# A change to a kernel

A Trainium2 kernel in raw Bass. Each change is traced through the code before it is run; then its result is given, and at the end why.

## The inputs

From the reference program:

~~~python
kernel_name = 'mk_seq_postln_d1_jaxref_r8_b9e803'
~~~

The reference program's inputs, by name, type and shape:

~~~text
L0_attn_input_embeds: bfloat16 [4, 1024, 128]
L0_attn_Wq: bfloat16 [1024, 128]
L0_attn_bq: bfloat16 [1024]
L0_attn_Wk: bfloat16 [1024, 128]
L0_attn_bk: bfloat16 [1024]
L0_attn_Wv: bfloat16 [1024, 128]
L0_attn_bv: bfloat16 [1024]
L0_attn_Wo: bfloat16 [128, 1024]
L0_attn_bo: bfloat16 [128]
L0_ffn_w12: float32 [8, 256, 128]
L0_ffn_w3: float32 [8, 128, 128]
L0_ffn_shared_w1: float32 [512, 128]
L0_ffn_shared_w2: float32 [512, 128]
L0_ffn_shared_w3: float32 [128, 512]
L0_ffn_router_w: float32 [8, 128]
L0_ffn_expert_bias: float32 [8]
~~~

## The kernel

This version passes the check below. Parts that the changes do not touch are left out, as marked.

~~~python
from contextlib import ExitStack
import numpy as np
import concourse.bass as bass
from concourse import mybir
F32 = mybir.dt.float32
F32R = mybir.dt.float32r
BF16 = mybir.dt.bfloat16
ALU = mybir.AluOpType
ACT = mybir.ActivationFunctionType
AX = mybir.AxisListType
P = 128
NB, S, D = 4, 1024, 128
NH, DH = 16, 64
PAIRS = NH // 2
NT = NB * S // P
KT = S // P
NE, FH = 8, 128
NSH = 4
NBLK = NE + NSH
GT = 4
NG = NT // GT
EPS = 1e-5
SCALE = DH ** -0.5
BODIES = NB * PAIRS // 2
LEAD = 12
PBUF = 8
HALF = 512
PRO_EVACS = 11
CHAIN = NE + 3
BODY_EVACS = 16
EVAC_AT = 0
PV_AT = {5: (0, 1), 6: (2, 3), 7: (4, 5)}
PV_LATE = {0: (6,), 1: (7,)}
ODD = ({0: ("q", 0), 2: ("q", 1), 4: ("k", 0), 6: ("k", 1), 10: ("m", 0)}, {2: ("v", 0), 4: ("v", 1), 10: ("m", 0)})
V_SLOT = 1
SC = 1
ORDER = ((1, 0, 2), (1, 0, 2))
def odd_products(t, last):
    kept = {kind: True for kind in "qkvm"}
    if last:
        kept["q"] = kept["k"] = False
        if t >= V_SLOT + 2 - 0 or t == 2:
            kept["v"] = False
        if t == 3:
            kept["v"] = kept["m"] = False
    return {s: x for s, x in ODD[t % 2].items() if kept[x[0]]}
def is_static(x):
    return isinstance(x, int)
def build(nc, a, out):
    ctx = ExitStack()
    with ctx:
        def sb(name, shape, dt):
            return ctx.enter_context(nc.sbuf_tensor(name, shape, dt))
        def sem(name):
            return ctx.enter_context(nc.semaphore(name))
        ARENA = NT * NH * DH
# ... lines 57 to 63 left out
        x1 = xT[:].rearrange("p (t d) -> p t d", t=NT)
        xtok = sb("xtok", [P, NT, D], BF16)
        wqkv = sb("wqkv", [P, 3, NH * DH], BF16)
        wq, wk, wv = (wqkv[:, k, :] for k in range(3))
        bq = sb("bq", [P, PAIRS], BF16)
        bk = sb("bk", [P, PAIRS], BF16)
        bqf = sb("bqf", [P, PAIRS], F32)
        bkf = sb("bkf", [P, PAIRS], F32)
        bv = sb("bv", [1, NH * DH], BF16)
        bo = sb("bo", [1, D], BF16)
        wo = sb("wo", [P, PAIRS, D], BF16)
        w3 = wqkv[:].rearrange("p a n -> p (a n)").bitcast(F32).rearrange("p (b d) -> p b d", b=NBLK)
        w_hi = sb("w_hi", [P, 2 * NBLK, FH], F32R)
        w_lo = sb("w_lo", [P, 2 * NBLK, FH], F32R)
        rw = sb("rw", [P, 3, NE], BF16)
        rw_rest = sb("rw_rest", [P, 2, NE], F32)
        ebias = sb("ebias", [P, NE], F32)
        earlier = sb("earlier", [P, NE, NE], F32)
        cos = sb("cos", [P, S], BF16)
        sin = sb("sin", [P, S], BF16)
        ident = sb("ident", [P, P], BF16)
        ones = sb("ones", [1, P], BF16)
        eps = sb("eps", [P, GT], F32)
        power = sb("power", [P, GT], F32)
        qk_aug = sb("qk_aug", [P, 2, 2, 2, S], BF16)
        q_aug, k_aug = qk_aug[:, :, :, 0, :], qk_aug[:, :, :, 1, :]
        qk_raw = sb("qk_raw", [P, 2, S], BF16)
        qk_swap = sb("qk_swap", [P, 2, S], BF16)
        qk_cos = sb("qk_cos", [P, 2, S], BF16)
        qk_rope = sb("qk_rope", [P, 2, S], BF16)
# ... lines 94 to 99 left out
        recip = sb("recip", [P, 2, KT], F32)
        aug_f = qk_aug[:].rearrange("p a b k s -> p (a b k s)").bitcast(F32)
        raw_w = sb("raw_w", [P, 2 * NBLK, FH], F32)
        sum1 = sb("sum1", [P, GT, D], F32)
        attn_tr = qk_raw
        stat = sb("stat", [P, GT, 6], F32)
        spacer = sb("spacer", [P, 1], F32)
        mv = sb("mv", [P, GT, 2], F32)
        var = sb("var", [P, GT], F32)
        rstd = sb("rstd", [P, GT], F32)
        shift = sb("shift", [P, GT], F32)
        x1T = sb("x1T", [P, NB * S], F32R)
        x1Tb = qk_cos[:].rearrange("p a s -> p (a s)")
        sig, sel, rank, gate = (
            qk_rope[:].rearrange("p a s -> p (a s)").bitcast(F32)[:, NT * NE * k:NT * NE * (k + 1)]
            .rearrange("p (t e) -> p t e", t=NT) for k in range(4))
        above = aug_f[:, 0:NT * NE * NE].rearrange("p (t e f) -> p t e f", t=NT, e=NE)
        equal = aug_f[:, NT * NE * NE:2 * NT * NE * NE].rearrange("p (t e f) -> p t e f", t=NT, e=NE)
        silu = prob[:].rearrange("p a s -> p (a s)").bitcast(F32)[:, 0:1024].rearrange("p (a s) -> p a s", a=2)
        acc = sb("acc", [P, 2, D], F32)
        pS = ctx.enter_context(nc.psum_tensor("pS", [P, 2, 512], F32))
        pY = ctx.enter_context(nc.psum_tensor("pY", [P, 2, 512], F32))
        ring = ctx.enter_context(nc.psum_tensor("ring", [P, 2, 1024], F32))
        odd = pY[:, 1, :]
        o_view = pY[:, 0, 0:4 * (DH + 1)].rearrange("p (q c) -> p q c", q=4)
        odd_m = pY[0:2 * KT, 1, 0:P // 2].bitcast(BF16)
        ld_qk = sem("ld_qk")
        ld_v = sem("ld_v")
        ld_rope = sem("ld_rope")
        ld_w = sem("ld_w")
        ld_b = sem("ld_b")
        ld_w3 = sem("ld_w3")
        ld_id = sem("ld_id")
        aug_zero = sem("aug_zero")
        memz = [sem("zeros_even"), sem("zeros_odd")]
        consts = sem("consts")
        bias_f = sem("bias_f")
        score_full = sem("score_full")
# ... lines 138 to 145 left out
        scaled = sem("scaled")
# ... lines 147 to 156 left out
        w_split = sem("w_split")
        r_split = sem("r_split")
        tr_full = sem("tr_full")
        tr_done = sem("tr_done")
        y_full = sem("y_full")
        sum1_done = sem("sum1_done")
# ... lines 163 to 173 left out
        rt = sem("rt")
# ... lines 175 to 182 left out
        BLOCKS = [(0, 64), (32, 96)]
        MROW = [32, 0]
        ZROW = 34
        @block.sync
        def _(sp):
# ... lines 188 to 191 left out
            sp.dma_start(wk, a["wkT"]).then_inc(ld_qk, 16)
            sp.dma_start(cos[:], a["cos"]).then_inc(ld_rope, 16)
            sp.dma_start(sin[:], a["sin"]).then_inc(ld_rope, 16)
            sp.dma_start(wv, a["wvT"]).then_inc(ld_v, 16)
            sp.dma_start(bv[:], a["bv"]).then_inc(ld_v, 16)
            sp.dma_start(ident[:], a["ident"]).then_inc(ld_id, 16)
            def swap():
                for r in range(2):
                    sp.dma_start(qk_swap[64 * r:64 * r + 64, :, :],
                                 qk_raw[64 - 64 * r:128 - 64 * r, :, :]).then_inc(swap_in, 16)
            def spread(par, old=True):
                for h in range(2):
                    for b in BLOCKS[h]:
                        sp.dma_start(qk_aug[b:b + 32, par, h, :, :],
                                     qk_rope[b:b + 32, :, :]).then_inc(aug_in, 16)
                if old:
                    for h in range(2):
                        sp.dma_start(q_aug[MROW[h]:MROW[h] + 2, par, h, :],
                                     k_aug[ZROW:ZROW + 2, par, 0, :]).then_inc(aug_in, 16)
            def maxima(par, h):
                sp.dma_start(q_aug[MROW[h]:MROW[h] + 2, par, h, :], nmax_t[:]).then_inc(mrow_in, 16)
# ... lines 213 to 215 left out
            sp.wait_ge(rope0, 8)
            spread(0, old=False)
            sp.dma_start(xT[:, S:], a["xT"][:, S:]).then_inc(ld_qk, 16)
            sp.wait_ge(bias_done, 2)
            swap()
            sp.wait_ge(misc_done, PRO_EVACS)
            maxima(0, 0)
            sp.dma_start(xtok[:], a["xtok"]).then_inc(ld_b, 16)
            sp.dma_start(bo[:], a["bo"]).then_inc(ld_b, 16)
            sp.dma_start(wo[:], a["woT"]).then_inc(ld_b, 16)
            sp.dma_start(raw_w[:], a["w_upT"]).then_inc(ld_w, 16)
            sp.dma_start(raw_rw[:], a["rwT"]).then_inc(ld_b, 16)
            sp.dma_start(ebias[:], a["ebias"]).then_inc(ld_b, 16)
            sp.dma_start(earlier[:], a["earlier"]).then_inc(ld_b, 16)
            def body(j, last=False):
                evacs = j * BODY_EVACS + PRO_EVACS
                for t in range(4):
                    g = j * 4 + t
                    n = j * 2 + t // 2
                    order = sorted(odd_products(t, last).items())
                    if t % 2 == 0 and not (last and t == 2):
                        if not (is_static(j) and j == 0 and t == 0):
                            sp.wait_ge(st_full, g * 16)
                        sp.wait_ge(rope_done, n * 2 + 2)
                        spread((t // 2 + 1) % 2)
                    for i, (_, (kind, _)) in enumerate(order):
                        if kind == "m":
                            sp.wait_ge(misc_done, evacs + i + 1)
                            maxima(((t + 1) % 4) // 2, (t + 1) % 2)
                    evacs = evacs + len(order)
                    if t % 2 == 0 and not last:
                        sp.wait_ge(bias_done, n * 2 + 4)
                        swap()
# ... lines 249 to 260 left out
        def _(pe):
            def score_mm(r, par, h, q, half):
                mm = pe.matmul(ring[:, r, half * 512:half * 512 + 512], q_aug[:, par, h, q * P:q * P + P],
                               k_aug[:, par, h, half * 512:half * 512 + 512], start=True, stop=True)
                if half:
                    mm.then_inc(score_full, 1)
            def qk_mm(kind, half, n_b, n_p):
                w = wq if kind == "q" else wk
                pe.matmul(odd, w[:, bass.ts(n_p, P)], xT[:, bass.ds(n_b * S + half * 512, 512)],
                          start=True, stop=True).then_inc(misc_full, 1)
            def v_mm(half, n_b, n_p):
                for k in range(4):
                    o = pY[:, 1, k * P:k * P + P]
                    pe.matmul(o, xT[:, bass.ds(n_b * S + half * 512 + k * P, P)], wv[:, bass.ts(n_p, P)],
                              start=True, stop=False, skip_group_check=True)
                    mm = pe.matmul(o, ones[:], bv[:, bass.ts(n_p, P)], start=False, stop=True,
                                   skip_group_check=True)
                mm.then_inc(misc_full, 1)
            def max_tr(head_par):
                pe.transpose(odd_m, nmax_hl[:, head_par, :], ident[:]).then_inc(misc_full, 1)
            def pv_mm(par, h, qh, kt):
                for q in range(4):
                    mm = pe.matmul(o_view[:, q, :], prob[:, kt, q * P:q * P + P], vt[:, par, kt, h, :],
                                   start=(kt == 0 and q == 0), stop=(kt == KT - 1), skip_group_check=True)
                mm.then_inc(pv_done, 1)
            pe.wait_ge(ld_qk, 80)
            qk_mm("q", 0, 0, 0)
# ... lines 288 to 309 left out
            pe.wait_ge(ld_qk, 96)
            def body(j, last=False):
                evacs = j * BODY_EVACS + PRO_EVACS
                for t in range(4):
                    g = j * 4 + t
                    par, h = t // 2, t % 2
                    extra = odd_products(t, last)
                    for s in range(16):
                        qh, kt = s // 8, s % 8
                        e = g * 16 + s
                        begin = is_static(j) and j == 0 and t == 0
                        if s == 0:
                            pe.wait_ge(mrow_in, g * 16 + 16)
                        if not (begin and s < 2):
                            pe.wait_ge(exp_done, e - 1)
                        pe.matmul(pS[:, s % 2, :], k_aug[:, par, h, kt * P:kt * P + P],
                                  q_aug[:, par, h, qh * HALF:qh * HALF + HALF],
                                  start=True, stop=True).then_inc(st_full, 1)
                        def scores():
                            m = 8 * t + s // 2 + LEAD
                            if s % 2 == SC and not (last and m >= 32):
                                t1 = (m // 8) % 4
                                if t1 % 2 == 0 and m % 8 == 0:
                                    pe.wait_ge(aug_in, (j * 2 + t // 2) * 96 + 160)
                                pe.wait_ge(max_done, j * 32 + m - 1)
                                for half in range(2):
                                    score_mm(m % 2, t1 // 2, t1 % 2, m % 8, half)
                        def products():
                            if not (begin and qh == 0):
                                tp = (t - 1) % 4 if qh == 0 else t
                                for k in PV_LATE.get(kt, ()):
                                    pv_mm(tp // 2, tp % 2, 1 - qh, k)
                            for k in PV_AT.get(kt, ()):
                                if k == 0 and not (begin and qh == 0):
                                    pe.wait_ge(out_copied, g * 2 + qh)
                                pv_mm(par, h, qh, k)
                        def odd_product():
                            nonlocal evacs
                            if s in extra:
                                kind, half = extra[s]
                                if kind == "m":
                                    pe.wait_ge(hl_done, g + 2)
                                pe.wait_ge(misc_done, evacs)
                                evacs = evacs + 1
                                if kind == "m":
                                    max_tr((t + 1) % 2)
                                elif kind == "v":
                                    if t < 2:
                                        v_mm(half, j // 4, j % 4 * 2 + 1)
                                    else:
                                        v_mm(half, (j + 1) // 4, (j + 1) % 4 * 2)
                                else:
                                    qk_mm(kind, half, (j + 1) // 4, (j + 1) % 4 * 2 + t // 2)
                        for step in ORDER[s % 2]:
                            (scores, products, odd_product)[step]()
                if last:
                    for i, late in sorted(PV_LATE.items()):
                        pe.wait_ge(exp_done, g * 16 + 15 + i)
                        for k in late:
                            pv_mm(1, 1, 1, k)
            body(0)
            with pe.Fori(1, BODIES - 1) as j:
                body(j)
            body(BODIES - 1, True)
            pe.wait_ge(scaled, NB * NH)
            pe.wait_ge(ld_b, 96)
            def b1_tr(T, r):
                for c in range(PAIRS):
                    mm = pe.matmul(ring[:, r, c * P:c * P + P], attn_t[:, T, c * P:c * P + P], ident[:],
                                   start=True, stop=True, skip_group_check=True)
                mm.then_inc(tr_full, 1)
            def b1_proj(T, r):
                for c in range(PAIRS):
                    pe.matmul(pY[:, r, 0:D], attn_tr[:, r, c * P:c * P + P], wo[:, c, :],
                              start=(c == 0), stop=False)
                pe.matmul(pY[:, r, 0:D], ones[:], bo[:], start=False, stop=True).then_inc(y_full, 1)
            pe.wait_ge(max_done, NB * NH * KT)
            pe.wait_ge(misc_done, (BODIES - 1) * BODY_EVACS + PRO_EVACS + 5)
            b1_tr(0, 0)
            def x1_tr():
                for u in range(GT):
                    mm = pe.matmul(pS[:, 0, u * P:u * P + P], x1[:, x1_at[0] * GT + u, :], ident[:],
                                   start=True, stop=True, skip_group_check=True)
                mm.then_inc(x1t_full, 1)
            x1_at = [0]
            def router(G):
                pe.wait_ge(x1t_b, G + 1)
                for u in range(GT):
                    for part in range(3):
                        mm = pe.matmul(pS[:, 1, bass.ds((G * GT + u) * NE, NE)],
                                       x1Tb[:, u * P:u * P + P], rw[:, part, :],
                                       start=(part == 0), stop=(part == 2), skip_group_check=True)
                mm.then_inc(logit_full, 1)
            def b1_group(G, last=False):
                begin = is_static(G) and G == 0
                for u in range(GT):
                    T = G * GT + u
                    if not (last and u == GT - 1):
                        if not (begin and u == 0):
                            pe.wait_ge(tr_done, T)
                        b1_tr(T + 1, (u + 1) % 2)
                    if u == 0 and not (is_static(G) and G < 2):
                        router(G - 2)
                    if u == 2 and not begin:
                        pe.wait_ge(x1_done, G)
                        x1_at[0] = G - 1
                        x1_tr()
                    pe.wait_ge(tr_done, T + 1)
                    if not (begin and u < 2):
                        pe.wait_ge(sum1_done, T - 1)
                    b1_proj(T, u % 2)
            pe.wait_ge(r_split, 5)
            b1_group(0)
            b1_group(1)
            with pe.Fori(2, NG - 1) as G:
                b1_group(G)
            b1_group(NG - 1, True)
            router(NG - 2)
            pe.wait_ge(x1_done, NG)
            x1_at[0] = NG - 1
            x1_tr()
            router(NG - 1)
            pe.wait_ge(w_split, 2)
            pe.wait_ge(ld_w3, 16)
            pe.wait_ge(x1t_r, NG)
            pe.wait_ge(x1t_b, NG)
            pe.wait_ge(eneg_done, 1)
            pe.wait_ge(sum1_done, NT)
            Y = [pY[:, 0, :], pY[:, 1, :], ring[:, 1, 512:1024]]
            H = [(pS[:, 0, :], pS[:, 1, :]), (ring[:, 0, 0:512], ring[:, 0, 512:1024])]
            def ffn_up(G, c, first):
                i = G * NBLK + c
                for k in range(2):
                    if not (first and c < 2):
                        pe.wait_ge((silu_done, hid_done)[k], i - 1)
                    b = 2 * c + k
                    for part in range(2):
                        mm = pe.matmul(H[c % 2][k], (w_hi, w_lo)[part][:, b, :], x1T[:, bass.ts(G, 512)],
                                       start=(part == 0), stop=(part == 1))
                mm.then_inc(h_full, 1)
            def ffn_down(G, c, gp, first):
                u, part = c // 3, c % 3
                if not (first and u == 0):
                    pe.wait_ge(ac, (G * GT + u - 1) * CHAIN + (4, 8, 9)[part])
                for b in range(4):
                    blk = part * 4 + b
                    o = Y[part][:, b * D:b * D + D] if part < 2 else Y[2][:, 0:D]
                    mm = pe.matmul(o, hid[:, gp, blk, u * P:u * P + P], w3[:, blk, :],
                                   start=(part < 2 or b == 0), stop=(part < 2 or b == 3),
                                   skip_group_check=True)
                mm.then_inc(yp_full, 1)
            def ffn_group(G, gp, first=False, second=False):
                for c in range(NBLK):
                    ffn_up(G, c, first)
                    if not first:
                        if c == 0:
                            pe.wait_ge(hid_done, G * NBLK)
                        ffn_down(G - 1, c, 1 - gp, second)
            ffn_group(0, 0, True)
            ffn_group(1, 1, False, True)
            with pe.Fori(1, NG // 2) as i:
                ffn_group(i * 2, 0)
                ffn_group(i * 2 + 1, 1)
            pe.wait_ge(hid_done, NG * NBLK)
            for c in range(NBLK):
                ffn_down(NG - 1, c, 1, False)
        @block.vector
        def _(dve):
            def aug_ones(h):
                dve.memset(k_aug[MROW[h]:MROW[h] + 2, :, h, :], 1.0).then_inc(aug_zero, 1)
# ... lines 480 to 492 left out
            for k in range(2):
                dve.wait_ge(misc_done, 2 * k + 2)
                dve.tensor_scalar(qk_raw[:, k, :], qk_raw[:, k, :], (bqf, bkf)[k][:, 0:1], None,
                                  ALU.add).then_inc(rope0, 1)
            for k in range(2):
                dve.wait_ge(rope0, k + 1)
                dve.tensor_tensor(qk_cos[:, k, :], qk_raw[:, k, :], cos[:], ALU.mult).then_inc(rope0, 1)
            aug_ones(1)
            dve.wait_ge(swap_in, 32)
            for k in range(2):
                dve.tensor_tensor(qk_swap[:, k, :], qk_swap[:, k, :], sin[:], ALU.mult).then_inc(rope0, 1)
            for k in range(2):
                dve.wait_ge(rope0, 5 + k)
                dve.tensor_tensor(qk_rope[:, k, :], qk_cos[:, k, :], qk_swap[:, k, :], ALU.add).then_inc(rope0, 1)
            def row_max(r, hp, q, count):
                dve.wait_ge(score_full, count)
                dve.tensor_reduce(nmax[:, hp, q:q + 1], ring[:, r, :], AX.X, ALU.max,
                                  negate=True).then_inc(max_done, 1)
            def split_max(hp, head):
                dve.wait_ge(max_done, head * 8 + 8)
                dve.tensor_copy(nmax_hl[:, hp, 0:KT], nmax[:, hp, :]).then_inc(hi_done, 1)
                dve.wait_ge(hi_done, head + 1)
                dve.tensor_tensor(nmax_hl[:, hp, KT:2 * KT], nmax[:, hp, :], nmax_hl[:, hp, 0:KT],
                                  ALU.subtract).then_inc(hl_done, 1)
            def copy_out(g, hp, half, first):
                dve.wait_ge(pv_done, g * 16 + half * 8 + 8)
                if half == 0 and not first:
                    dve.wait_ge(scaled, g - 1)
                dve.tensor_copy(o_sum[:, hp, 4 * half:4 * half + 4, :], o_view).then_inc(out_copied, 1)
            def reciprocals(g, hp):
                dve.wait_ge(out_copied, g * 2 + 2)
                dve.reciprocal(recip[:, hp, :], o_sum[:, hp, :, DH]).then_inc(rec_done, 1)
            for m in range(LEAD):
                if m == KT:
                    split_max(0, 0)
                row_max(m % 2, m // 8, m % 8, m + 1)
            def body(j, last=False):
                for t in range(4):
                    g = j * 4 + t
                    begin = is_static(j) and j == 0 and t == 0
                    for u in range(KT):
                        m = 8 * t + u + LEAD
                        if not (last and m >= 32):
                            row_max(m % 2, (m // 8) % 2, m % 8, j * 32 + m + 1)
                        if u == 0 and not begin:
                            copy_out(g - 1, (t + 1) % 2, 1, False)
                        if u == 1 and not begin:
                            reciprocals(g - 1, (t + 1) % 2)
                        if u == 3 and not (last and t == 3):
                            split_max((t + 1) % 2, g + 1)
                        if u == 4:
                            copy_out(g, t % 2, 0, is_static(j) and g < 2)
                if last:
                    copy_out(g, 1, 1, False)
                    reciprocals(g, 1)
            body(0)
            with dve.Fori(1, BODIES - 1) as j:
                body(j)
            body(BODIES - 1, True)
            dve.wait_ge(ld_b, 96)
            dve.tensor_copy(rw[:, 0, :], raw_rw[:]).then_inc(r_split, 1)
            dve.wait_ge(r_split, 1)
            dve.tensor_tensor(rw_rest[:, 0, :], raw_rw[:], rw[:, 0, :], ALU.subtract).then_inc(r_split, 1)
            dve.wait_ge(r_split, 2)
            dve.tensor_copy(rw[:, 1, :], rw_rest[:, 0, :]).then_inc(r_split, 1)
            dve.wait_ge(r_split, 3)
            dve.tensor_tensor(rw_rest[:, 1, :], rw_rest[:, 0, :], rw[:, 1, :], ALU.subtract).then_inc(r_split, 1)
            dve.wait_ge(r_split, 4)
            dve.tensor_copy(rw[:, 2, :], rw_rest[:, 1, :]).then_inc(r_split, 1)
            dve.wait_ge(w_split, 2)
            def x1tb_evac(G):
                dve.wait_ge(x1t_r, G + 1)
                if not (is_static(G) and G == 0):
                    dve.wait_ge(logit_full, G)
                dve.tensor_copy(x1Tb[:, 0:512], pS[:, 0, :]).then_inc(x1t_b, 1)
            def moments(count):
                dve.wait_ge(stat_done, count * GT)
                dve.memset(spacer[:], 0.0)
                for u in range(GT):
                    ins = dve.bn_aggr(mv[:, u, :], stat[:, u, :])
                ins.then_inc(mv_done, 1)
            def shifts(count):
                dve.wait_ge(rstd_done, count)
                dve.scalar_tensor_tensor(shift[:], mv[:, :, 0], -1.0, rstd[:], ALU.mult,
                                         ALU.mult).then_inc(shift_done, 1)
                dve.wait_ge(shift_done, count)
            def b1_stat(G, u):
                dve.wait_ge(sum1_done, G * GT + u + 1)
                dve.bn_stats(stat[:, u, :], sum1[:, u, :]).then_inc(stat_done, 1)
            def b1_group(G):
                if not (is_static(G) and G == 0):
                    dve.wait_ge(x1_done, G)
                for u in range(GT):
                    dve.wait_ge(y_full, G * GT + u + 1)
                    dve.tensor_tensor(sum1[:, u, :], pY[:, u % 2, 0:D], xtok[:, G * GT + u, :],
                                      ALU.add).then_inc(sum1_done, 1)
                    if u:
                        b1_stat(G, u - 1)
                b1_stat(G, GT - 1)
                moments(G + 1)
                if not (is_static(G) and G == 0):
                    x1tb_evac(G - 1)
                shifts(G + 1)
                for u in range(GT):
                    ins = dve.tensor_scalar(x1[:, G * GT + u, :], sum1[:, u, :], rstd[:, u:u + 1],
                                            shift[:, u:u + 1], ALU.mult, ALU.add)
                ins.then_inc(x1_done, 1)
            b1_group(0)
# ... lines 601 to 603 left out
            Y = [pY[:, 0, :], pY[:, 1, :], ring[:, 1, 512:1024]]
            H2 = [pS[:, 1, :], ring[:, 0, 512:1024]]
            def up(G, c, gp):
                i = G * NBLK + c
                dve.wait_ge(h_full, i + 1)
                dve.wait_ge(silu_done, i + 1)
                dve.tensor_tensor(hid[:, gp, c, :], silu[:, c % 2, :], H2[c % 2], ALU.mult).then_inc(hid_done, 1)
            def down(G, c, gp, first):
                u, part = c // 3, c % 3
                T = G * GT + u
                n = T * CHAIN
                dve.wait_ge(yp_full, T * 3 + part + 1)
                if part < 2:
                    for b in range(4):
                        e = part * 4 + b
                        y, weight = Y[part][:, b * D:b * D + D], gate[:, T, e:e + 1]
                        if e > 1:
                            dve.wait_ge(ac, n + e - 1)
                        if e == 1:
                            ins = dve.tensor_scalar(acc[:, 1, :], y, weight, None, ALU.mult)
                        else:
                            ins = dve.scalar_tensor_tensor(acc[:, e % 2, :], y, weight,
                                                           x1[:, T, :] if e == 0 else acc[:, e % 2, :],
                                                           ALU.mult, ALU.add)
                        ins.then_inc(ac, 1)
                else:
                    dve.wait_ge(ac, n + NE - 1)
                    dve.tensor_tensor(acc[:, 0, :], Y[2][:, 0:D], acc[:, 0, :], ALU.add).then_inc(ac, 1)
                    if u == 0 and not first:
                        dve.wait_ge(stored[gp], G // 2 * 16)
                    dve.wait_ge(ac, n + NE + 1)
                    dve.tensor_tensor(sum2[:, gp, u, :], acc[:, 0, :], acc[:, 1, :], ALU.add).then_inc(ac, 1)
                    dve.wait_ge(ac, n + NE + 2)
                    dve.bn_stats(stat[:, u, :], sum2[:, gp, u, :]).then_inc(ac, 1)
                    if u == GT - 1:
                        dve.wait_ge(ac, n + CHAIN)
                        dve.memset(spacer[:], 0.0)
                        for v in range(GT):
                            ins = dve.bn_aggr(mv[:, v, :], stat[:, v, :])
                        ins.then_inc(mv_done, 1)
            def finish(G, gp):
                shifts(NG + G + 1)
                for u in range(GT):
                    ins = dve.tensor_scalar(sum2[:, gp, u, :], sum2[:, gp, u, :], rstd[:, u:u + 1],
                                            shift[:, u:u + 1], ALU.mult, ALU.add)
                ins.then_inc(out_ready, 1)
            def group(G, gp, first=False, done=False):
                for c in range(NBLK):
                    up(G, c, gp)
                    if not first:
                        down(G - 1, c, 1 - gp, is_static(G) and G < 3)
                    if done and c == 1:
                        finish(G - 2, gp)
            mine = sel.unsqueeze(3).to_broadcast([P, NT, NE, NE])
            other = sel.unsqueeze(2).to_broadcast([P, NT, NE, NE])
            routing = [
                lambda: dve.tensor_scalar(rank, sig, 1.0, None, ALU.add),
                lambda: dve.reciprocal(sig, rank),
                lambda: dve.tensor_tensor(sel, sig, ebias[:].unsqueeze(1).to_broadcast([P, NT, NE]), ALU.add),
                lambda: dve.tensor_tensor(above, other, mine, ALU.is_gt),
                lambda: dve.tensor_tensor(equal, other, mine, ALU.is_equal),
                lambda: dve.tensor_tensor(equal, equal, earlier[:].unsqueeze(1).to_broadcast([P, NT, NE, NE]),
                                          ALU.mult),
                lambda: dve.tensor_tensor(above, above, equal, ALU.add),
                lambda: dve.tensor_reduce(rank, above, AX.X, ALU.add),
                lambda: dve.scalar_tensor_tensor(gate, rank, 1.5, sig, ALU.is_lt, ALU.mult),
            ]
            dve.wait_ge(eneg_done, 1)
            for c in range(NBLK):
                up(0, c, 0)
                if c < len(routing):
                    if c:
                        dve.wait_ge(rt, c)
                    routing[c]().then_inc(rt, 1)
            dve.wait_ge(rt, len(routing))
            group(1, 1)
            group(2, 0, done=True)
            group(3, 1, done=True)
            with dve.Fori(2, NG // 2) as i:
                group(i * 2, 0, done=True)
                group(i * 2 + 1, 1, done=True)
            finish(NG - 2, 0)
            for c in range(NBLK):
                down(NG - 1, c, 1, False)
            finish(NG - 1, 1)
        @block.scalar
        def _(act):
            def evac(kind, half, par):
                if kind == "m":
                    act.activation(nmax_t[:], odd_m, ACT.Copy).then_inc(misc_done, 1)
                elif kind == "v":
                    act.activation(vt[:, par, 4 * half:4 * half + 4, :, 0:DH],
                                   odd.rearrange("p (k h c) -> p k h c", k=4, h=2),
                                   ACT.Copy).then_inc(misc_done, 1)
                else:
                    act.activation(qk_raw[:, 0 if kind == "q" else 1, half * 512:half * 512 + 512], odd,
                                   ACT.Copy).then_inc(misc_done, 1)
            pro = ([("q", 0), ("q", 1), ("k", 0), ("k", 1), ("v", 0), ("v", 1)]
                   + [("q", 0), ("q", 1), ("k", 0), ("k", 1), ("m", 0)])
            for i, (kind, half) in enumerate(pro):
# ... lines 704 to 709 left out
                evac(kind, half, 0)
            def body(j, last=False):
                evacs = j * BODY_EVACS + PRO_EVACS
                for t in range(4):
                    g = j * 4 + t
                    n = j * 2 + t // 2
                    extra = odd_products(t, last)
                    for s in range(16):
                        e = g * 16 + s
                        if not (is_static(j) and j == 0 and t == 0 and s < PBUF):
                            act.wait_ge(pv_done, e - PBUF + 1)
                        act.wait_ge(st_full, e + 1)
                        act.activation(prob[:, s % PBUF, :], pS[:, s % 2, :], ACT.Exp,
                                       scale=SCALE).then_inc(exp_done, 1)
                        if s - EVAC_AT in extra:
                            kind, half = extra[s - EVAC_AT]
                            evacs = evacs + 1
                            if kind == "q" and half == 0:
                                act.wait_ge(cos_done, n * 2 + 2)
                                act.wait_ge(swap_in, n * 32 + 64)
                            if kind == "v" and half == 0 and not (is_static(j) and j == 0 and t < 2):
                                act.wait_ge(pv_done, (g - V_SLOT) * 16)
                            if kind == "m":
                                act.wait_ge(mrow_in, g * 16 + 16)
                            act.wait_ge(misc_full, evacs)
                            evac(kind, half, (t // 2 + 1) % 2)
# ... lines 736 to 738 left out
            body(BODIES - 1, True)
            act.wait_ge(cos_done, 2 * (NB * PAIRS - 1))
            act.wait_ge(swap_in, 32 * NB * PAIRS)
            def x1t_evac(G):
                act.wait_ge(x1t_full, G + 1)
                act.activation(x1T[:, bass.ts(G, 512)], pS[:, 0, :], ACT.Copy).then_inc(x1t_r, 1)
            def b1_group(G):
                for u in range(GT):
                    act.wait_ge(tr_full, G * GT + u + 1)
                    if not (is_static(G) and G == 0 and u < 2):
                        act.wait_ge(y_full, G * GT + u - 1)
                    act.activation(attn_tr[:, u % 2, :], ring[:, u % 2, :], ACT.Copy).then_inc(tr_done, 1)
                    if u == 3 and not (is_static(G) and G == 0):
                        x1t_evac(G - 1)
            b1_group(0)
            b1_group(1)
            with act.Fori(2, NG) as G:
                b1_group(G)
            x1t_evac(NG - 1)
            act.wait_ge(logit_full, NG)
            act.activation(sig.rearrange("p t e -> p (t e)"), pS[:, 1, 0:NT * NE], ACT.Exp,
                           scale=-1.0).then_inc(eneg_done, 1)
            H1 = [pS[:, 0, :], ring[:, 0, 0:512]]
            def group(G, first=False):
                for c in range(NBLK):
                    i = G * NBLK + c
                    act.wait_ge(h_full, i + 1)
                    if not (first and c < 2):
                        act.wait_ge(hid_done, i - 1)
                    act.activation(silu[:, c % 2, :], H1[c % 2], ACT.Silu).then_inc(silu_done, 1)
            group(0, True)
            group(1)
            with act.Fori(1, NG // 2) as i:
# ... lines 772 to 774 left out
        def _(pool):
            def scale(g, hp):
                pool.wait_ge(rec_done, g + 1)
                at = g // NH * (KT * NH * DH) + g % NH * DH
                to = arena[:, bass.ds(at, KT * NH * DH)].rearrange("p (q c) -> p q c", q=KT)[:, :, 0:DH]
                pool.tensor_tensor(to, o_sum[:, hp, :, 0:DH], recip[:, hp, :].unsqueeze(2).to_broadcast([P, KT, DH]),
                                   ALU.mult).then_inc(scaled, 1)
            def rotate(n, first):
                col = n % PAIRS
                for k in range(2):
                    pool.tensor_tensor(qk_raw[:, k, :], qk_raw[:, k, :],
                                       (bq, bk)[k][:, bass.ds(col, 1)].to_broadcast([P, S]),
                                       ALU.add).then_inc(bias_done, 1)
                if not is_static(n):
                    scale(n * 2 - 5, 1)
                for k in range(2):
                    pool.wait_ge(bias_done, (n - 1) * 2 + 1 + k)
                    pool.tensor_tensor(qk_cos[:, k, :], qk_raw[:, k, :], cos[:], ALU.mult).then_inc(cos_done, 1)
                pool.wait_ge(swap_in, n * 32 + 32)
                for k in range(2):
                    pool.tensor_tensor(qk_swap[:, k, :], qk_swap[:, k, :], sin[:], ALU.mult).then_inc(sin_done, 1)
                if first:
                    pool.wait_ge(aug_in, 64)
                else:
                    pool.wait_ge(aug_in, n * 96 - 32)
                for k in range(2):
                    pool.wait_ge(cos_done, (n - 1) * 2 + 1 + k)
                    pool.wait_ge(sin_done, (n - 1) * 2 + 1 + k)
                    pool.tensor_tensor(qk_rope[:, k, :], qk_cos[:, k, :], qk_swap[:, k, :],
                                       ALU.add).then_inc(rope_done, 1)
            pool.memset(qk_aug[:, 1].rearrange("p b k s -> p (b k s)").bitcast(F32), 0.0).then_inc(memz[1], 1)
            pool.wait_ge(ld_rope, 32)
# ... lines 807 to 809 left out
            def pair(n):
                pool.wait_ge(misc_done, (n - 2) * (BODY_EVACS // 2) + PRO_EVACS + 4)
                pool.wait_ge(rope_done, (n - 2) * 2 + 2)
                rotate(n, False)
                scale(n * 2 - 4, 0)
            pair(2)
            with pool.Fori(3, NB * PAIRS) as n:
                pair(n)
            for g in range(NB * NH - 5, NB * NH - 2):
                scale(g, g % 2)
            pool.wait_ge(ld_w, 16)
            pool.tensor_copy(w_hi[:], raw_w[:]).then_inc(w_split, 1)
            pool.wait_ge(w_split, 1)
            pool.tensor_tensor(w_lo[:], raw_w[:], w_hi[:].bitcast(F32), ALU.subtract).then_inc(w_split, 1)
            for g in range(NB * NH - 2, NB * NH):
                scale(g, g % 2)
            with pool.Fori(0, 2 * NG) as G:
                pool.wait_ge(mv_done, G + 1)
                pool.tensor_tensor(var[:], mv[:, :, 1], eps[:], ALU.add).then_inc(var_done, 1)
                pool.wait_ge(var_done, G + 1)
                pool.tensor_tensor(rstd[:], var[:], power[:], ALU.pow).then_inc(rstd_done, 1)
_IN = ["xT", "xtok", "wqT", "wkT", "wvT", "bqT", "bkT", "bv", "bo", "woT", "w_upT", "w_downT", "rwT",
       "ebias", "cos", "sin", "ident", "earlier"]
def kernel(L0_attn_input_embeds, L0_attn_Wq, L0_attn_bq, L0_attn_Wk, L0_attn_bk, L0_attn_Wv, L0_attn_bv,
           L0_attn_Wo, L0_attn_bo, L0_ffn_w12, L0_ffn_w3, L0_ffn_shared_w1, L0_ffn_shared_w2,
           L0_ffn_shared_w3, L0_ffn_router_w, L0_ffn_expert_bias):
    import concourse.bacc as bacc
    from concourse.bass_utils import run_bass_kernel_spmd
    x = np.asarray(L0_attn_input_embeds).reshape(NB * S, D)
    bf16 = x.dtype
    freq = (1.0 / 10000.0 ** (np.arange(0, DH, 2, dtype=np.float32) / np.float32(DH))).astype(np.float32)
    angle = freq[:, None] * np.arange(S, dtype=np.float32)[None, :]
    cos, sin = np.cos(angle), np.sin(angle)
    w12 = np.asarray(L0_ffn_w12).reshape(2 * NE, FH, D)
    sw = np.stack([np.asarray(L0_ffn_shared_w1).reshape(NSH, FH, D),
                   np.asarray(L0_ffn_shared_w2).reshape(NSH, FH, D)], axis=1).reshape(2 * NSH, FH, D)
    sw3 = np.asarray(L0_ffn_shared_w3).reshape(D, NSH, FH).transpose(1, 0, 2)
    col = np.arange(NH * DH).reshape(PAIRS, 2, 2, DH // 2).transpose(0, 2, 1, 3).reshape(-1)
    host = {
        "xT": x.T,
        "xtok": x.reshape(NT, P, D).transpose(1, 0, 2),
        "wqT": np.asarray(L0_attn_Wq)[col].T,
        "wkT": np.asarray(L0_attn_Wk)[col].T,
        "wvT": np.asarray(L0_attn_Wv).T,
        "bqT": np.asarray(L0_attn_bq)[col].reshape(PAIRS, P).T,
        "bkT": np.asarray(L0_attn_bk)[col].reshape(PAIRS, P).T,
        "bv": np.asarray(L0_attn_bv).reshape(1, NH * DH),
        "bo": np.asarray(L0_attn_bo).reshape(1, D),
        "woT": np.asarray(L0_attn_Wo).T.reshape(PAIRS, P, D).transpose(1, 0, 2),
        "w_upT": np.concatenate([w12, sw]).transpose(2, 0, 1),
        "w_downT": np.concatenate([np.asarray(L0_ffn_w3), sw3]).transpose(2, 0, 1),
        "rwT": np.asarray(L0_ffn_router_w).T,
        "ebias": np.broadcast_to(np.asarray(L0_ffn_expert_bias)[None, :], (P, NE)),
        "cos": np.concatenate([cos] * 4).astype(bf16),
        "sin": np.concatenate([-sin, -sin, sin, sin]).astype(bf16),
        "ident": np.eye(P, dtype=np.float32).astype(bf16),
        "earlier": np.broadcast_to(np.tril(np.ones((NE, NE), np.float32), -1), (P, NE, NE)),
    }
    nc = bacc.Bacc("TRN2", target_bir_lowering=False, num_devices=1)
    arrays, aps = {}, {}
    for name in _IN:
        arr = np.ascontiguousarray(host[name])
        arrays["in_" + name] = arr
        aps[name] = nc.dram_tensor("in_" + name, arr.shape, mybir.dt.from_np(arr.dtype), kind="ExternalInput").ap()
    out = nc.dram_tensor("out_dram", (NB * S, D), F32, kind="ExternalOutput").ap()
    build(nc, aps, out.rearrange("(t p) d -> p t d", p=P))
    r = run_bass_kernel_spmd(nc, [arrays], core_ids=[0])
    return r.results[0]["out_dram"].reshape(NB, S, D)
~~~

## The check

Each version is built for the chip and then run in the instruction-level simulator with its race detector on. The run must end, and the outputs must be finite and agree with the reference within bounds. A version can fail by a data race, a semaphore race, a deadlock, NaN or inf, wrong values, a read of memory that it has not written, or a refusal by the build. The simulator fills memory that was never written with NaN and refuses most reads of bytes that still belong to an earlier tile. The race detector takes semaphore waits and drains, with what follows from them, as order. Queue order serves between TensorE's matmuls and transposes, except in the row-tile case below; on another engine it does not order a compute instruction's write after an earlier compute instruction's read, whatever the distance. It also counts as data races, when nothing orders them, two engines on one PSUM bank and 32-partition quadrant, reads included; two matmuls from different row tiles of one tiling mode into one bank and quadrant; and two Pool instructions in which different Q7 cores both read or both write the same 16 partitions, the cores being counted from each operand's start partition. A wait on an engine's compute instruction covers its earlier compute instructions. Most reads of SBUF or PSUM bytes last written under another tensor's name are refused, padding included.

## Change 1, to the kernel above

~~~diff
--- before.py
+++ after.py
@@ -20,6 +20,7 @@
 GT = 4
 NG = NT // GT
 EPS = 1e-5
+LOWEST = 3e38
 SCALE = DH ** -0.5
 BODIES = NB * PAIRS // 2
 LEAD = 12
@@ -78,7 +79,7 @@
         rw = sb("rw", [P, 3, NE], BF16)
         rw_rest = sb("rw_rest", [P, 2, NE], F32)
         ebias = sb("ebias", [P, NE], F32)
-        earlier = sb("earlier", [P, NE, NE], F32)
+        order = sb("order", [P, NE], F32)
         cos = sb("cos", [P, S], BF16)
         sin = sb("sin", [P, S], BF16)
         ident = sb("ident", [P, P], BF16)
@@ -110,11 +111,12 @@
         shift = sb("shift", [P, GT], F32)
         x1T = sb("x1T", [P, NB * S], F32R)
         x1Tb = qk_cos[:].rearrange("p a s -> p (a s)")
-        sig, sel, rank, gate = (
+        sig, sel, sig1, gate = (
             qk_rope[:].rearrange("p a s -> p (a s)").bitcast(F32)[:, NT * NE * k:NT * NE * (k + 1)]
             .rearrange("p (t e) -> p t e", t=NT) for k in range(4))
-        above = aug_f[:, 0:NT * NE * NE].rearrange("p (t e f) -> p t e f", t=NT, e=NE)
-        equal = aug_f[:, NT * NE * NE:2 * NT * NE * NE].rearrange("p (t e f) -> p t e f", t=NT, e=NE)
+        marks, hot1, hot2 = (aug_f[:, NT * NE * k:NT * NE * (k + 1)].rearrange("p (t e) -> p t e", t=NT)
+                             for k in range(3))
+        top = aug_f[:, 3 * NT * NE:3 * NT * NE + NT]
         silu = prob[:].rearrange("p a s -> p (a s)").bitcast(F32)[:, 0:1024].rearrange("p (a s) -> p a s", a=2)
         acc = sb("acc", [P, 2, D], F32)
         pS = ctx.enter_context(nc.psum_tensor("pS", [P, 2, 512], F32))
@@ -122,6 +124,8 @@
         ring = ctx.enter_context(nc.psum_tensor("ring", [P, 2, 1024], F32))
         odd = pY[:, 1, :]
         o_view = pY[:, 0, 0:4 * (DH + 1)].rearrange("p (q c) -> p q c", q=4)
+        projected = [pY[:, 0, 0:D], pY[:, 1, 0:D], pS[:, 1, 0:D], pY[:, 1, 0:D]]
+        logits = pY[:, 0, D:D + NT * NE]
         odd_m = pY[0:2 * KT, 1, 0:P // 2].bitcast(BF16)
         ld_qk = sem("ld_qk")
         ld_v = sem("ld_v")
@@ -226,7 +230,7 @@
             sp.dma_start(raw_w[:], a["w_upT"]).then_inc(ld_w, 16)
             sp.dma_start(raw_rw[:], a["rwT"]).then_inc(ld_b, 16)
             sp.dma_start(ebias[:], a["ebias"]).then_inc(ld_b, 16)
-            sp.dma_start(earlier[:], a["earlier"]).then_inc(ld_b, 16)
+            sp.dma_start(order[:], a["order"]).then_inc(ld_b, 16)
             def body(j, last=False):
                 evacs = j * BODY_EVACS + PRO_EVACS
                 for t in range(4):
@@ -371,18 +375,19 @@
             with pe.Fori(1, BODIES - 1) as j:
                 body(j)
             body(BODIES - 1, True)
-            pe.wait_ge(scaled, NB * NH)
+            pe.wait_ge(scaled, NH)
             pe.wait_ge(ld_b, 96)
             def b1_tr(T, r):
                 for c in range(PAIRS):
                     mm = pe.matmul(ring[:, r, c * P:c * P + P], attn_t[:, T, c * P:c * P + P], ident[:],
                                    start=True, stop=True, skip_group_check=True)
                 mm.then_inc(tr_full, 1)
-            def b1_proj(T, r):
+            def b1_proj(u):
+                o = projected[u]
                 for c in range(PAIRS):
-                    pe.matmul(pY[:, r, 0:D], attn_tr[:, r, c * P:c * P + P], wo[:, c, :],
-                              start=(c == 0), stop=False)
-                pe.matmul(pY[:, r, 0:D], ones[:], bo[:], start=False, stop=True).then_inc(y_full, 1)
+                    pe.matmul(o, attn_tr[:, u % 2, c * P:c * P + P], wo[:, c, :],
+                              start=(c == 0), stop=False, skip_group_check=True)
+                pe.matmul(o, ones[:], bo[:], start=False, stop=True, skip_group_check=True).then_inc(y_full, 1)
             pe.wait_ge(max_done, NB * NH * KT)
             pe.wait_ge(misc_done, (BODIES - 1) * BODY_EVACS + PRO_EVACS + 5)
             b1_tr(0, 0)
@@ -396,34 +401,38 @@
                 pe.wait_ge(x1t_b, G + 1)
                 for u in range(GT):
                     for part in range(3):
-                        mm = pe.matmul(pS[:, 1, bass.ds((G * GT + u) * NE, NE)],
+                        mm = pe.matmul(pY[:, 0, bass.ds(D + (G * GT + u) * NE, NE)],
                                        x1Tb[:, u * P:u * P + P], rw[:, part, :],
                                        start=(part == 0), stop=(part == 2), skip_group_check=True)
                 mm.then_inc(logit_full, 1)
             def b1_group(G, last=False):
                 begin = is_static(G) and G == 0
+                pe.wait_ge(scaled, NB * NH if last else ((G + 1) // 2 + 1) * NH)
                 for u in range(GT):
                     T = G * GT + u
                     if not (last and u == GT - 1):
                         if not (begin and u == 0):
                             pe.wait_ge(tr_done, T)
                         b1_tr(T + 1, (u + 1) % 2)
-                    if u == 0 and not (is_static(G) and G < 2):
-                        router(G - 2)
                     if u == 2 and not begin:
                         pe.wait_ge(x1_done, G)
                         x1_at[0] = G - 1
                         x1_tr()
                     pe.wait_ge(tr_done, T + 1)
-                    if not (begin and u < 2):
+                    if u == 3:
                         pe.wait_ge(sum1_done, T - 1)
-                    b1_proj(T, u % 2)
+                        if not (is_static(G) and G < 2):
+                            router(G - 2)
+                    elif not begin:
+                        pe.wait_ge(sum1_done, T - (1 if u == 1 else 3))
+                    b1_proj(u)
             pe.wait_ge(r_split, 5)
             b1_group(0)
             b1_group(1)
             with pe.Fori(2, NG - 1) as G:
                 b1_group(G)
             b1_group(NG - 1, True)
+            pe.wait_ge(sum1_done, NT)
             router(NG - 2)
             pe.wait_ge(x1_done, NG)
             x1_at[0] = NG - 1
@@ -559,7 +568,6 @@
             dve.tensor_tensor(rw_rest[:, 1, :], rw_rest[:, 0, :], rw[:, 1, :], ALU.subtract).then_inc(r_split, 1)
             dve.wait_ge(r_split, 4)
             dve.tensor_copy(rw[:, 2, :], rw_rest[:, 1, :]).then_inc(r_split, 1)
-            dve.wait_ge(w_split, 2)
             def x1tb_evac(G):
                 dve.wait_ge(x1t_r, G + 1)
                 if not (is_static(G) and G == 0):
@@ -584,7 +592,7 @@
                     dve.wait_ge(x1_done, G)
                 for u in range(GT):
                     dve.wait_ge(y_full, G * GT + u + 1)
-                    dve.tensor_tensor(sum1[:, u, :], pY[:, u % 2, 0:D], xtok[:, G * GT + u, :],
+                    dve.tensor_tensor(sum1[:, u, :], projected[u], xtok[:, G * GT + u, :],
                                       ALU.add).then_inc(sum1_done, 1)
                     if u:
                         b1_stat(G, u - 1)
@@ -654,27 +662,37 @@
                         down(G - 1, c, 1 - gp, is_static(G) and G < 3)
                     if done and c == 1:
                         finish(G - 2, gp)
-            mine = sel.unsqueeze(3).to_broadcast([P, NT, NE, NE])
-            other = sel.unsqueeze(2).to_broadcast([P, NT, NE, NE])
+            def each(x):
+                return x.unsqueeze(1).to_broadcast([P, NT, NE])
+            def spread_top():
+                return top.unsqueeze(2).to_broadcast([P, NT, NE])
+            def highest(hot):
+                return [
+                    lambda: dve.tensor_reduce(top, sel, AX.X, ALU.max),
+                    lambda: dve.tensor_tensor(marks, sel, spread_top(), ALU.is_equal),
+                    lambda: dve.tensor_tensor(marks, marks, each(order[:]), ALU.mult),
+                    lambda: dve.tensor_reduce(top, marks, AX.X, ALU.max),
+                    lambda: dve.tensor_tensor(hot, marks, spread_top(), ALU.is_equal),
+                ]
             routing = [
-                lambda: dve.tensor_scalar(rank, sig, 1.0, None, ALU.add),
-                lambda: dve.reciprocal(sig, rank),
-                lambda: dve.tensor_tensor(sel, sig, ebias[:].unsqueeze(1).to_broadcast([P, NT, NE]), ALU.add),
-                lambda: dve.tensor_tensor(above, other, mine, ALU.is_gt),
-                lambda: dve.tensor_tensor(equal, other, mine, ALU.is_equal),
-                lambda: dve.tensor_tensor(equal, equal, earlier[:].unsqueeze(1).to_broadcast([P, NT, NE, NE]),
-                                          ALU.mult),
-                lambda: dve.tensor_tensor(above, above, equal, ALU.add),
-                lambda: dve.tensor_reduce(rank, above, AX.X, ALU.add),
-                lambda: dve.scalar_tensor_tensor(gate, rank, 1.5, sig, ALU.is_lt, ALU.mult),
+                lambda: dve.tensor_scalar(sig1, sig, 1.0, None, ALU.add),
+                lambda: dve.reciprocal(sig, sig1),
+                lambda: dve.tensor_tensor(sel, sig, each(ebias[:]), ALU.add),
+                *highest(hot1),
+                lambda: dve.scalar_tensor_tensor(sel, hot1, -LOWEST, sel, ALU.mult, ALU.add),
+                *highest(hot2),
+                lambda: dve.tensor_tensor(hot1, hot1, hot2, ALU.add),
+                lambda: dve.tensor_tensor(gate, hot1, sig, ALU.mult),
             ]
+            step = 0
             dve.wait_ge(eneg_done, 1)
             for c in range(NBLK):
                 up(0, c, 0)
-                if c < len(routing):
-                    if c:
-                        dve.wait_ge(rt, c)
-                    routing[c]().then_inc(rt, 1)
+                for _ in range(2 if c < len(routing) - NBLK else 1):
+                    if step:
+                        dve.wait_ge(rt, step)
+                    routing[step]().then_inc(rt, 1)
+                    step += 1
             dve.wait_ge(rt, len(routing))
             group(1, 1)
             group(2, 0, done=True)
@@ -756,7 +774,7 @@
                 b1_group(G)
             x1t_evac(NG - 1)
             act.wait_ge(logit_full, NG)
-            act.activation(sig.rearrange("p t e -> p (t e)"), pS[:, 1, 0:NT * NE], ACT.Exp,
+            act.activation(sig.rearrange("p t e -> p (t e)"), logits, ACT.Exp,
                            scale=-1.0).then_inc(eneg_done, 1)
             H1 = [pS[:, 0, :], ring[:, 0, 0:512]]
             def group(G, first=False):
@@ -829,7 +847,7 @@
                 pool.wait_ge(var_done, G + 1)
                 pool.tensor_tensor(rstd[:], var[:], power[:], ALU.pow).then_inc(rstd_done, 1)
 _IN = ["xT", "xtok", "wqT", "wkT", "wvT", "bqT", "bkT", "bv", "bo", "woT", "w_upT", "w_downT", "rwT",
-       "ebias", "cos", "sin", "ident", "earlier"]
+       "ebias", "cos", "sin", "ident", "order"]
 def kernel(L0_attn_input_embeds, L0_attn_Wq, L0_attn_bq, L0_attn_Wk, L0_attn_bk, L0_attn_Wv, L0_attn_bv,
            L0_attn_Wo, L0_attn_bo, L0_ffn_w12, L0_ffn_w3, L0_ffn_shared_w1, L0_ffn_shared_w2,
            L0_ffn_shared_w3, L0_ffn_router_w, L0_ffn_expert_bias):
@@ -863,7 +881,7 @@
         "cos": np.concatenate([cos] * 4).astype(bf16),
         "sin": np.concatenate([-sin, -sin, sin, sin]).astype(bf16),
         "ident": np.eye(P, dtype=np.float32).astype(bf16),
-        "earlier": np.broadcast_to(np.tril(np.ones((NE, NE), np.float32), -1), (P, NE, NE)),
+        "order": np.broadcast_to(NE - np.arange(NE, dtype=np.float32)[None, :], (P, NE)),
     }
     nc = bacc.Bacc("TRN2", target_bir_lowering=False, num_devices=1)
     arrays, aps = {}, {}
~~~

### Trace

1. Hunks in order.
- `LOWEST` added; SBUF `earlier` becomes `order` [128, 8], still one DMA on `ld_b`.
- `rank` renamed `sig1`; `marks`, `hot1`, `hot2`, `top` become views of `aug_f`.
- `projected` = pY bank 0, pY bank 1, pS bank 1, pY bank 1; `logits` = pY bank 0, columns 128..383.
- PE: the wait on `scaled` drops from 64 to 16, with a new wait per group; `b1_proj` writes `projected[u]`; `router` writes pY bank 0 and moves to u == 3; the `sum1_done` waits change; a wait for `sum1_done` 32 is added before `router(NG - 2)`.
- DVE: the wait `w_split` 2 is removed; `sum1` reads `projected[u]`; the routing list is rewritten.
- ACT: the Exp reads `logits`. Host: `order` = 8..1.

2. Does `scaled` per group still cover `attn_t`? `scale(g)` writes batch g // 16, that is tiles 8b..8b+7. `b1_tr(0, 0)` needs batch 0: 16. Group G reads tiles up to 4G+4. G=0: tile 4, batch 0, wait 16. G=1: tile 8, batch 1, wait (1+1)·16 = 32. G=5: tile 24, batch 3, wait 64. G=7: 64. Pool issues `scale` in rising g, so a count covers the earlier heads. The tile reads are ordered.

3. What else did `scaled` ≥ 64 order? `scale(63)` waits `rec_done` 64, and `reciprocals(63)` waits `out_copied` 128. So the old wait placed all of PE's later work after DVE's last read of pY bank 0: `dve.tensor_copy(o_sum[:, hp, 4 * half:4 * half + 4, :], o_view)` in `copy_out(g, 1, 1, False)` with g = 63. The first new write there is `b1_proj(0)` of group 0, a `start=True` matmul into `pY[:, 0, 0:D]`, which overlaps `o_view` columns 0..259. Which of PE's waits before it reaches that copy?

4. PE's waits, one by one.
- Inside the last body, `out_copied, g * 2 + qh` is at most 127. The last copy is increment 128.
- `scaled` 16: heads 0..15 only.
- `ld_b` 96: loads.
- `max_done` 512: in the last body `row_max` stops at m = 31, which is t = 2, u = 3, count 480+32 = 512. That comes before the last copy.
- `misc_done` 15·16+11+5 = 256: ACT evacuations inside the body.
- `tr_done` 1: ACT's copy, after waits on `tr_full`, `cos_done` 62 and `swap_in` 1024. These lead back to `rotate(31)`, well before head 63.
- `r_split` 5: DVE's split of `raw_rw`, queued behind the last copy.

5. Does `pe.wait_ge(r_split, 5)` close it? The fifth increment sits on `dve.tensor_copy(rw[:, 2, :], rw_rest[:, 1, :])`. On DVE's queue this follows `copy_out(63, …)` and `reciprocals(63)`, and `reciprocals` itself holds `dve.wait_ge(out_copied, g * 2 + 2)` = 128. The check also counts a wait on an engine's compute instruction as covering its earlier compute instructions. This wait precedes `b1_group(0)`, so `b1_proj(0)` is ordered after the copy. `b1_tr(0, 0)` precedes the wait but writes `ring`, last read by `row_max` (`max_done` 512). The suspicion of step 3 closes.

6. The removed `dve.wait_ge(w_split, 2)` and the old `scaled` wait also tied Pool's `rotate` to later writers. Pool's lines 807 to 809, after `rotate`, are left out. Printed: `pair(31)` runs `rotate(31)`, which reads `qk_raw`, `qk_cos`, `qk_swap`.
- ACT writes `attn_tr` = `qk_raw` after `cos_done` 62 and `swap_in` 1024, unchanged.
- DVE writes `x1Tb` = `qk_cos`, last read by the `rope_done` adds, count 62. SP waits `rope_done, n * 2 + 2` with n = 30, which is 62, then spreads; PE waits `aug_in` 30·96+160 = 3040 in the last body; DVE follows PE through `score_full`. Ordered.
- `x1` overlays `xT`, read by PE matmuls before `y_full`.
- `raw_w`, `w_hi`, `w_lo` have no DVE access, and PE still waits `w_split` 2. Pool reaches `mv_done` after `scale(63)`, which needs only `rec_done` 64, so no cycle forms.

7. Bank reuse in `b1_proj`. Tile T's read makes `sum1_done` T+1.
- u=0, bank pY0: previous reader T−4, needs T−3, wait T−3.
- u=1, pY1: previous reader T−2, needs T−1, wait T−1.
- u=2, pS1: reader T−4, wait T−3.
- u=3, pY1: reader T−2, wait T−1, also in group 0 (value 2).
For G=1: waits 1, 4, 3, 6. For G=7: 25, 28, 27, 30. In group 0, pY1 follows ACT's last `odd_m` read by `misc_done` 256. pS1 follows the last Exp through `tr_done`, later on ACT. DVE reads each after `y_full` T+1. All four slots are covered.

8. `router` in pY0 beside DVE's read of columns 0..127. The Trainium skill, "PSUM — Partial Sum Buffer", counts two engines on one bank and quadrant as a collision even at disjoint columns. `router(G - 2)` follows `sum1_done` T−1 = 4G+2, which covers the read of tile 4G (4G+1). DVE's next pY0 read, tile 4G+4, waits `y_full` of a later matmul; matmuls complete in program order by the same page. The tail routers follow `sum1_done` 32. No overlap remains.

9. Written-bits: `b1_proj(0)` with `start` clears the bank's bits, not data, so finished logits survive. Router groups run back to back with three parts each, and a projection group is nine consecutive matmuls, so no two groups are open together. Columns reach 128+31·8+7 = 383 < 512. ACT reads `logits` after `logit_full` 8, when all 256 columns are written, and `eneg_done` 1 precedes FFN writes to `Y[0]`.

10. Can the moved router deadlock or lose `x1Tb`? `router(G - 2)` needs `x1t_b` G−1, from `x1tb_evac(G - 2)` in DVE group G−1, which needs `logit_full` G−2 from PE group G−1. For G=7: `x1t_b` 6, `logit_full` 5. `x1tb_evac(6)` needs `logit_full` 6, given at u=3 of PE group 7 after `sum1_done` 30, which DVE reaches earlier. `x1_tr` into pS0 follows `x1_done` G, later on DVE than `x1tb_evac(G - 2)`, which waited `x1t_r`. pS0 and `x1Tb` stay ordered.

11. Routing. Length 3+5+1+5+2 = 16; c < 4 takes two steps, 8+8 = 16, final wait `rt` 16. Each step waits on the previous one, covering in-place reuse of `marks`, `top`, `sel`. Each view is written before it is read; `aug_f` columns reach 800 of 4096, under the name `qk_aug`, after `eneg_done`. `order` arrives under `ld_b` 96. All operands are fp32 SBUF from partition 0. A tie gives marks 8−e, whose maximum is the lowest index, as `earlier` did. −3e38 + `sel` is finite in fp32. `gate` = top-two mask × `sig`, as before.

12. Weighing. Every dropped order found a substitute, the bank waits match, and the routing result is the same. The riskiest access is `b1_proj(0)` writing pY bank 0 after the last `o_view` copy, closed by `pe.wait_ge(r_split, 5)`. The residual risk is a race through the omitted lines. The version should pass.

Verdict before the run: it passes the check (chance of passing: 77 in 100).

### Result

The version passed the check.

## Why change 1 passed

A near version failed with a data race:

~~~text
PsumBankConflict: PSUM bank conflict (core 0): PE WRITE(pY) and the earlier DVE READ(pY) both use PSUM bank 2, partitions 0-31, and nothing orders them: the earlier instruction is DVE instruction #855 and engine PE is only synchronized with DVE instructions through #854.
Prior Instruction I-4227 : DVE TensorTensor wait:S[y_full]>=1 out=[dt.float32@sum1_set:[[512, 128], [1, 128]]] in=[dt.float32@pY_set:[[1024, 128], [1, 128]], dt.bfloat16@xtok_set:[[4096, 128], [1, 128]]] op=AluOpType.add  update:S[sum1_done]++1
[cut]
~~~

From that version to this one (the hunks that bear on the fault; 11 others are left out):

~~~diff
--- before.py
+++ after.py
@@ -123,5 +125,6 @@
         odd = pY[:, 1, :]
         o_view = pY[:, 0, 0:4 * (DH + 1)].rearrange("p (q c) -> p q c", q=4)
-        projected = [pY[:, u % 2, u // 2 * D:u // 2 * D + D] for u in range(GT)]
+        projected = [pY[:, 0, 0:D], pY[:, 1, 0:D], pS[:, 1, 0:D], pY[:, 1, 0:D]]
+        logits = pY[:, 0, D:D + NT * NE]
         odd_m = pY[0:2 * KT, 1, 0:P // 2].bitcast(BF16)
         ld_qk = sem("ld_qk")
@@ -419,6 +420,10 @@
                         x1_tr()
                     pe.wait_ge(tr_done, T + 1)
-                    if not begin:
-                        pe.wait_ge(sum1_done, T - 3)
+                    if u == 3:
+                        pe.wait_ge(sum1_done, T - 1)
+                        if not (is_static(G) and G < 2):
+                            router(G - 2)
+                    elif not begin:
+                        pe.wait_ge(sum1_done, T - (1 if u == 1 else 3))
                     b1_proj(u)
             pe.wait_ge(r_split, 5)
~~~

The message reports two engines on one bank and quadrant with nothing ordering them. The Trainium skill, "PSUM — Partial Sum Buffer", states that this needs an ordering wait even at disjoint columns.

The near version had `pY[:, u % 2, u // 2 * D:u // 2 * D + D]`, so tiles 0 and 2 shared `pY[:, 0]`, at columns 0..127 and 128..255, and `if not begin:` skipped every `sum1_done` wait in group 0. The message names the reader: I-4227, the `sum1` add after `y_full` ≥ 1, tile 0. The writer's line is cut off, but the message fixes it: PE is synchronized with DVE only through the instruction before that add, so the write precedes tile 4's wait for `sum1_done` 1, and tile 2's `b1_proj` is the only printed write to `pY[:, 0]` between tile 0's and tile 4's. `T - 3` is also short for later groups, where tile T−2 needs T−1 (not run that far).

The passing version holds through `projected = [pY[:, 0, 0:D], pY[:, 1, 0:D], pS[:, 1, 0:D], pY[:, 1, 0:D]]`. Tile 2 leaves the bank, and the next write to `pY[:, 0]`, tile 4, waits `sum1_done` 4 − 3 = 1, the increment of that same add. u = 1 and u = 3 share `pY[:, 1]` and wait T−1; tile 3 waits 2 even in group 0. `router(G - 2)`, whose `logits` share `pY[:, 0]`, follows `sum1_done` 4G+2, past tile 4G's 4G+1. The chip was not run.

The trace in hindsight. Step 7 decided it: it matched each `projected` slot's previous reader to its `sum1_done` wait (1, 4, 3, 6 for G=1; 2 for tile 3), and step 8 applied the bank rule to `router`. Step 12 named the `r_split` 5 ordering as riskiest; the near version's fault lies in step 7's ground instead. Step 2 took `attn_t` to be `arena`, and step 6 took the `rope_done` total of 62 to include a first `rotate`; both rest on left-out lines. The pass settles step 12's doubt about a race through omitted lines, for the simulator only.

To carry over. When matmul outputs are reassigned to PSUM slots, list for each matmul the last other-engine access to its bank, whatever the columns, and check that the wait count reaches it, including the first group where waits are skipped.
